# A change to a kernel

A Trainium2 kernel in raw Bass. Each change is traced through the code before it is run; then its result is given, and at the end why.

## The inputs

From the reference program:

~~~python
kernel_name = 'mk_hybrid_d1_jaxref_r4_7a97df'
~~~

The reference program's inputs, by name, type and shape:

~~~text
L0_attn_a_x: float32 [8, 512, 256]
L0_attn_a_c_attn_w: float32 [768, 256]
L0_attn_a_c_attn_b: float32 [768]
L0_attn_a_q2l_w: float32 [32, 16]
L0_attn_a_q2l_b: float32 [32]
L0_attn_a_kv2l_w: float32 [32, 16]
L0_attn_a_kv2l_b: float32 [32]
L0_attn_a_l2o_w: float32 [16, 32]
L0_attn_a_l2o_b: float32 [16]
L0_attn_a_wqk_w: float32 [32, 32]
L0_attn_a_wqk_b: float32 [32]
L0_attn_a_cproj_w: float32 [256, 256]
L0_attn_a_cproj_b: float32 [256]
L0_attn_b_gamma: float32 [256]
L0_attn_b_beta: float32 [256]
L0_attn_b_in_w: float32 [256, 1024]
L0_attn_b_conv_w: float32 [512, 4]
L0_attn_b_conv_b: float32 [512]
L0_attn_b_xproj_w: float32 [512, 96]
L0_attn_b_dt_w: float32 [64, 512]
L0_attn_b_dt_b: float32 [512]
L0_attn_b_A_log: float32 [512, 16]
L0_attn_b_D_skip: float32 [512]
L0_attn_b_conv_w_b: float32 [512, 4]
L0_attn_b_conv_b_b: float32 [512]
L0_attn_b_xproj_w_b: float32 [512, 96]
L0_attn_b_dt_w_b: float32 [64, 512]
L0_attn_b_dt_b_b: float32 [512]
L0_attn_b_A_log_b: float32 [512, 16]
L0_attn_b_D_skip_b: float32 [512]
L0_attn_b_merge_w: float32 [1024, 512]
L0_attn_b_out_w: float32 [512, 256]
L0_ffn_w_gate: float32 [704, 256]
L0_ffn_w_up: float32 [704, 256]
L0_ffn_w_down: float32 [256, 704]
~~~

## The kernel

This version passes the check below. Parts that the changes do not touch are left out, as marked.

~~~python
from contextlib import ExitStack
import numpy as np
import concourse.bass as bass
from concourse import mybir
from concourse.alu_op_type import AluOpType as ALU
ACT = mybir.ActivationFunctionType
AX = mybir.AxisListType
F32 = mybir.dt.float32
BF16 = mybir.dt.bfloat16
I32 = mybir.dt.int32
P = 128
B, T, C = 8, 512, 256
TT = T // P
CK = C // P
H, HD, L = 16, 16, 32
# ... lines 16 to 18 left out
FT = (F + P - 1) // P
FR = F - (FT - 1) * P
FH = F // 2
BLK = 16
DI, DS, DC, DR = 512, 16, 4, 64
DT = DI // P
PAD = DC - 1
# ... lines 26 to 58 stand in the diff
            return ctx.enter_context(nc.sbuf_tensor("sb_" + name, shape, dt))
        def sem(name):
            return ctx.enter_context(nc.semaphore(name))
# ... lines 62 to 68 stand in the diff
        w_lat = [[sb(f"w_lat{w}{r}", [P, CK, HL]) for r in range(2)] for w in range(2)]
        b_lat = sb("b_lat", [P, 2 * 2 * MT])
# ... lines 71 to 82 left out
        w_dt = sb("w_dt", [DR, 2, DI])
        b_dt = sb("b_dt", [P, 2, DT])
        neg_a = sb("neg_a", [P, 2, DT, DS])
        d_skip = sb("d_skip", [P, 2, DT])
# ... lines 87 to 89 left out
        xin = sb("xin", [P, TT, C])
        x = sb("x", [P, TT, C])
        xh = sb("xh", [P, TT, C])
        xT = sb("xT", [P, CK, T])
# ... lines 94 to 96 left out
        ve, rstd, minus_half = sb("ve", [P, TT]), sb("rstd", [P, TT]), sb("minus_half", [P, TT])
        minus_one = sb("minus_one", [P, 1])
# ... lines 99 to 105 stand in the diff
            if start is not None:
                place[0] = start
            n = int(np.prod(shape))
            a = place[0]
            place[0] += n
            assert place[0] <= ARENA, place[0]
            v = arena[0:rows, a:a + n]
            if len(shape) == 2:
                v = v.rearrange("p (a b) -> p a b", b=shape[1])
            if len(shape) == 3:
                v = v.rearrange("p (a b c) -> p a b c", b=shape[1], c=shape[2])
            return v
# ... lines 118 to 130 left out
        sg = area(2, F)
        hh = area(F)
        hq = area(2, F)
# ... lines 134 to 157 stand in the diff
        qk17, bq17 = area(2, 2 * L, rows=17), area(3 * H, rows=17)
        kv2l_a, l2oT, mt17 = area(17, rows=L), area(HD, rows=L), area(HD, rows=17)
        lob = area(HD, rows=1)
# ... lines 161 to 166 stand in the diff
        G = Steps(sem("gpsimd_steps"), known.get("G", {}))
        def col(ap, n):
# ... lines 169 to 175 stand in the diff
            (bq17[HD:HD + 1], d["c_ones"][:, 0:3 * H]),
            (kv2l_a[:, 0:HD], d["kv2l_w"]), (kv2l_a[:, HD:HD + 1], d["kv2l_b"].rearrange("(a b) -> a b", b=1)),
# ... lines 178 to 215 left out
            return rows_gu[:, i * F:i * F + F] if i < 2 * CK else rows_d[:, (i - 2 * CK) * F:(i - 2 * CK) * F + F]
        def spread(scales, i, n):
# ... lines 218 to 223 stand in the diff
            return 6 + t % 2 if t < TT - 1 else 4
# ... lines 225 to 228 left out
        def _(sp):
            sp.sem_inc(s_out, 1)
            sp.wait_ge(V.sem, V.at(0, "cleared"))
# ... lines 232 to 246 stand in the diff
            def chain(b=0):
                v.wait_ge(V.sem, V.now(b))
            def quantize(b, *jobs):
                def own():
                    v.wait_ge(V.sem, V.now(b) - (len(jobs) - 1))
# ... lines 252 to 255 left out
                for src, n, i, _ in jobs:
                    own()
                    v.tensor_scalar(q_s[:, i, 0:n // BLK], q_amax[:, i, 0:n // BLK], 1.0 / 6.0, 1e-12,
                                    ALU.mult, ALU.max).then_inc(V.sem, V.mark())
# ... lines 260 to 286 left out
            def measure(src, b, i, part):
                lo, hi = 2 * part, 2 * part + 2
                chain(b)
                for t in range(lo, hi):
                    v.bn_stats(stats[:, t], src[:, t]).then_inc(V.sem, V.mark())
                chain(b)
                v.tensor_tensor(halves[:, 0, lo:hi], stats[:, lo:hi, 1], stats[:, lo:hi, 4], ALU.add
                                ).then_inc(V.sem, V.mark())
                v.tensor_tensor(halves[:, 1, lo:hi], stats[:, lo:hi, 1], stats[:, lo:hi, 4], ALU.subtract
                                ).then_inc(V.sem, V.mark())
                v.tensor_tensor(halves[:, 2, lo:hi], stats[:, lo:hi, 2], stats[:, lo:hi, 5], ALU.add
                                ).then_inc(V.sem, V.mark())
                chain(b)
                v.tensor_scalar(mean[:, lo:hi], halves[:, 0, lo:hi], 0.5, None, ALU.mult).then_inc(V.sem, V.mark())
                v.scalar_tensor_tensor(halves[:, 3, lo:hi], halves[:, 1, lo:hi], 0.25, halves[:, 1, lo:hi],
                                       ALU.mult, ALU.mult).then_inc(V.sem, V.mark())
                v.tensor_scalar(halves[:, 4, lo:hi], halves[:, 2, lo:hi], 1.0 / C, EPS, ALU.mult, ALU.add
                                ).then_inc(V.sem, V.mark())
                chain(b)
                v.tensor_tensor(ve[:, lo:hi], halves[:, 3, lo:hi], halves[:, 4, lo:hi], ALU.add
                                ).then_inc(V.sem, V.mark("var", i, part))
            def normalize(src, dst, b, i, part):
                v.wait_ge(G.sem, G.at(b, "rstd", i, part))
                for t in range(2 * part, 2 * part + 2):
                    v.tensor_scalar(dst[:, t], src[:, t], mean[:, t:t + 1], rstd[:, t:t + 1],
                                    ALU.subtract, ALU.mult).then_inc(V.sem, V.mark("normed", i, t))
# ... lines 313 to 317 left out
            def ffn(b, f, meanwhile, after):
                def add(t):
                    v.wait_ge(E.sem, E.at(b, "down", f, t))
                    v.tensor_tensor(x[:, t], x[:, t], psum[:, 6, 0:C], ALU.add
                                    ).then_inc(V.sem, V.mark("ffn_out", f, t))
                layernorm(x, ffn_rows[f], b, 1 if f == 0 else 4, 1)
                for t in range(TT):
# ... lines 325 to 333 left out
                    if t + 2 < TT:
                        v.wait_ge(G.sem, G.at(b, "xq", f, t))
# ... lines 336 to 345 left out
            v.memset(w_proj[:, :, :], 0.0).then_inc(V.sem, V.mark())
# ... lines 347 to 352 stand in the diff
            v.tensor_copy(mt17, psum[0:17, 0, 0:HD]).then_inc(V.sem, V.mark("mt17"))
            for i in range(3 * CK):
                if i >= 2:
                    v.wait_ge(G.sem, G.at(0, "wq", i - 2))
                quantize(0, (weight_rows(i), F, i % 2, ("wq", i)))
            v.wait_ge(s_xin, 16)
            for part in range(2):
# ... lines 360 to 367 stand in the diff
                    v.wait_ge(E.sem, E.start(b) if j < 2 else E.at(b, "lat_ps", j))
                    if j >= 2:
                        v.wait_ge(G.sem, G.at(b, "lat", j - 2))
                    v.scalar_tensor_tensor(cs[:, j % 2], psum[:, bank], b_lat[:, (2 * w) * MT + m:(2 * w) * MT + m + 1],
                                           cos[:, :], ALU.add, ALU.mult).then_inc(V.sem, V.mark())
                    v.scalar_tensor_tensor(sn[:, j % 2], psum[:, bank + 1],
                                           b_lat[:, (2 * w + 1) * MT + m:(2 * w + 1) * MT + m + 1],
                                           sin[:, :], ALU.add, ALU.mult).then_inc(V.sem, V.mark("rope", j))
# ... lines 376 to 424 left out
                v.memset(xs[:, :, 0:PAD], 0.0).then_inc(V.sem, V.mark())
                v.memset(xs[:, :, PAD + T:TP], 0.0).then_inc(V.sem, V.mark("padded"))
                chain(b)
                for s in range(2):
                    turns = [(k, 2 * pair + i) for pair in range(DT // 2) for k in range(1, DC) for i in range(2)]
                    for k, m in turns:
# ... lines 431 to 433 left out
                        else:
                            v.wait_ge(V.sem, V.now(b) - 1)
# ... lines 436 to 539 stand in the diff
                    v.tensor_tensor(half[:, j], half[:, j], psum[:, 4 + j % 2], ALU.add).then_inc(V.sem, V.mark("whole", j))
                    chain(b)
                    v.tensor_tensor(yg[:, j], zs[:, j], half[:, j], ALU.mult).then_inc(V.sem, V.mark("yg", j))
                def mixed_in(t):
                    v.wait_ge(G.sem, G.at(b, "residual"))
# ... lines 545 to 554 left out
        def _(g):
            def power(b, i, part):
                w = slice(2 * part, 2 * part + 2)
                g.wait_ge(V.sem, V.at(b, "var", i, part))
                nc.gpsimd.tensor_tensor(rstd[:, w], ve[:, w], minus_half[:, w], ALU.pow
                                        ).then_inc(G.sem, G.mark("rstd", i, part))
            def scale(b, dst, n, i, *name):
                g.wait_ge(V.sem, V.at(b, "grid", *name))
                nc.gpsimd.tensor_tensor(by_block(dst), by_block(qn[i]), spread(q_s, i, n), ALU.mult
                                        ).then_inc(G.sem, G.mark(*name))
            def ffn(b, f):
# ... lines 566 to 570 left out
                for t in range(TT):
# ... lines 572 to 574 left out
                    if t + 2 < TT:
                        scale(b, xq[:, t + 2], C, 2 + t % 2, "xq", f, t + 2)
            for i in range(3 * CK):
# ... lines 578 to 585 stand in the diff
                    g.wait_ge(V.sem, V.at(b, "rope", j))
                    nc.gpsimd.tensor_tensor(lat[w][:, m], cs[:, j % 2], sn[:, j % 2], ALU.add
                                            ).then_inc(G.sem, G.mark("lat", j))
                    nc.gpsimd.memset(qf[:, j * qh:j * qh + qh], 0.0).then_inc(G.sem, G.mark("qf_zero", j))
                nc.gpsimd.memset(beside, 0.0).then_inc(G.sem, G.mark("val_zero"))
                ffn(b, 0)
                for part in range(2):
                    power(b, 2, part)
# ... lines 594 to 617 stand in the diff
            def copy(dst, src, *name):
                nc.scalar.activation(dst, src, ACT.Copy).then_inc(A.sem, A.mark(*name))
# ... lines 620 to 623 left out
            def ffn(b, f):
# ... lines 625 to 629 left out
                for t in range(TT + 1):
# ... lines 631 to 636 left out
                    if t >= 1:
# ... lines 638 to 641 left out
                        copy(hqT[:, q % 2, 0:4], psum[:, 4].rearrange("p (a b) -> p a b", b=P))
                        copy(hqT[:, q % 2, 4], psum[:, 5, 0:P])
# ... lines 644 to 656 stand in the diff
                for r in range(2):
                    for k in range(CK):
                        copy(w_lat[w][r][:, k], psum[:, (1 + 4 * w + 2 * r + k) % 8], "w_lat")
# ... lines 660 to 665 left out
            for k in range(CK):
                for c in range(3):
                    n = min(T, 2 * F - c * T)
                    copy(w_gu[:, k, c * T:c * T + n], psum[:, 3 * k + c, 0:n], "w_gu", k, c)
            a.wait_ge(E.sem, E.at(0, "w_down"))
            for c in range(FT):
# ... lines 672 to 679 stand in the diff
                    for r in range(4):
                        o = L * r
                        nc.scalar.activation(qf[o:o + L, 4 * m + r], psum[o:o + L, m % 2], ACT.Identity,
                                             bias=b_qk[o:o + L, 0:1], scale=SCALE).then_inc(A.sem, A.mark("qf", m))
                for t in range(TT):
                    a.wait_ge(E.sem, E.at(b, "val_ps", t))
                    if t == 0:
                        a.wait_ge(G.sem, G.at(b, "val_zero"))
# ... lines 688 to 695 left out
                for i in range(TT * H // 2):
# ... lines 697 to 701 left out
                    for e in range(2):
                        c = t * H + 2 * g2 + e
                        nc.scalar.activation(pr[:, i % 2, e, 0:kl], psum[:, 2 * (i % 2) + e, 0:kl], ACT.Exp,
                                             bias=nmax[:, c:c + 1], accum_out=esum[:, c:c + 1]
# ... lines 706 to 710 left out
                for k in range(CK):
                    a.wait_ge(E.sem, E.at(b, "hT_ps", k))
                    nc.scalar.activation(xT[:, k], psum[:, k], ACT.Identity, bias=beta[:, k:k + 1],
                                         scale=gamma[:, k:k + 1]).then_inc(A.sem, A.mark("hT", k))
                a.wait_ge(V.sem, V.at(b, "padded"))
                def first_tap(s, m):
                    o = 0 if s == 0 else 2 * PAD
                    nc.scalar.activation(xc[s][:, m], xs[:, m, o:o + T], ACT.Identity, bias=b_conv[:, s, m:m + 1],
                                         scale=w_conv[:, s, m, 0:1]).then_inc(A.sem, A.mark("tap", s, m))
# ... lines 720 to 729 left out
                def silu_conv(s):
                    for m in range(DT):
                        a.wait_ge(V.sem, V.at(b, "conv", s, m))
                        nc.scalar.activation(xc[s][:, m], xc[s][:, m], ACT.Silu).then_inc(A.sem, A.mark("xc", s, m))
# ... lines 734 to 739 left out
                silu_z(2)
# ... lines 741 to 798 stand in the diff
            def accumulate(dst, pairs, *name):
                for i, (lhs, rhs) in enumerate(pairs):
                    mm = pe.matmul(dst, lhs, rhs, start=(i == 0), stop=(i == len(pairs) - 1))
                if name:
                    mm.then_inc(E.sem, E.mark(*name))
            def turn(dst, src, *name):
                mm = pe.transpose(dst, src, ident[0:src.shape[0], 0:src.shape[0]])
                if name:
                    mm.then_inc(E.sem, E.mark(*name))
            def turn_rows(b, which, k):
                if k >= 1:
                    pe.wait_ge(A.sem, A.at(b, "xT", which, k - 1))
# ... lines 811 to 821 left out
            def ffn(b, f, turn_first):
# ... lines 823 to 842 left out
                gate_up(0)
# ... lines 844 to 850 stand in the diff
                            latents(b, j, ("next_lat_ps", j), xT_ready=("xT", "next", CK - 1))
                    pe.wait_ge(G.sem, G.at(b, "hq", f, t))
                    if t >= 1:
                        pe.wait_ge(A.sem, A.at(b, "hqT_sb", f, t - 1))
                    for c in range(FT):
                        M = P if c < FT - 1 else FR
                        turn(psum[0:M, 4 + c // 4, (c % 4) * P:(c % 4) * P + P], hq[:, t % 2, c * P:c * P + M],
# ... lines 858 to 864 stand in the diff
                        pe.wait_ge(V.sem, V.at(b, "ffn_out", f, t - 1))
                    rows = [P] * (FT - 1) + [FR]
                    accumulate(psum[:, 6, 0:C],
# ... lines 868 to 901 left out
            pe.wait_ge(G.sem, G.at(0, "wq", 3 * CK - 1))
# ... lines 903 to 910 left out
            accumulate(psum[0:17, 7, 0:1], [(e16[:, :], ones[:, 0:1])], "set_up")
            pe.wait_ge(V.sem, V.at(0, "normed", "first", TT - 1))
            for k in range(CK):
# ... lines 914 to 921 stand in the diff
                        if 2 <= j < 2 * MT:
# ... lines 923 to 925 left out
                    if m >= 1:
                        q = m - 1
                        pe.wait_ge(G.sem, G.at(b, "lat", 2 * q))
# ... lines 929 to 937 left out
                def score(i):
# ... lines 939 to 945 left out
                    for e in range(2):
# ... lines 947 to 950 left out
                        mm = pe.matmul(dst[:, t * P:kl], identb[:, :], maskb[:, :], start=False, stop=True)
                    mm.then_inc(E.sem, E.mark("score", i))
                def mix(t, g4):
# ... lines 954 to 957 left out
                    for k in range(t + 1):
                        for r in range(4):
                            h = 4 * g4 + r
                            mm = pe.matmul(psum[L * r:L * r + L, 6 + t % 2, g4 * P:g4 * P + P],
# ... lines 962 to 1008 left out
                for m in range(DT):
                    accumulate(psum[:, 2 + m], [(w_in[:, k, m * P:m * P + P], xT[:, k]) for k in range(CK)], "xs_ps", m)
# ... lines 1011 to 1060 stand in the diff
                    accumulate(psum[:, 4 + j % 2],
                               [(w_merge[:, k, j * P:j * P + P], ycat[:, k]) for k in range(DT, 2 * DT)], "merged", j)
                pe.wait_ge(V.sem, V.at(b, "yg", DT - 1))
# ... lines 1064 to 1070 left out
        return {"V": V.table(), "A": A.table(), "E": E.table(), "G": G.table()}
def constants():
    bf16 = mybir.dt.np(BF16)
# ... lines 1074 to 1089 stand in the diff
def kernel(**inputs):
    import concourse.bacc as bacc
# ... lines 1092 to 1098 left out
    known = {}
    for _ in range(2):
# ... lines 1101 to 1104 left out
        known = hybrid_block(nc, known, d, out)
    result = run_bass_kernel_spmd(nc, [{"in_" + n: a for n, a in data.items()}], core_ids=[0])
    return result.results[0]["out_x"]
~~~

## The check

Each version is built for the chip and then run in the instruction-level simulator with its race detector on. The run must end, and the outputs must be finite and agree with the reference within bounds. A version can fail by a data race, a semaphore race, a deadlock, NaN or inf, wrong values, a read of memory that it has not written, or a refusal by the build. The simulator fills memory that was never written with NaN and refuses most reads of bytes that still belong to an earlier tile.

## Change 1, to the kernel above

~~~diff
--- before.py
+++ after.py
@@ -26,33 +26,36 @@
 TP = T + 2 * PAD
 XD = DR + 2 * DS
 EPS = 1e-5
-LATE_START, LATE_END = (2, 8), (6, 12)
-NORM_AT = (2, 6)
+NP, NQ = 2 * DT, DS // 2
+SLOTS = 4
+NORM_AT = ((5, 2), (6, 2))
 SCALE = float(L) ** -0.5
 NEG = -1e30
 MAGIC = 1.5 * 2.0 ** 22
 EXPONENT = 0x7F800000
+LEAST, MOST = -1e-30, 3e38
 TIE = 1.0 + 2.0 ** -22
 class Steps:
     def __init__(self, sem, known):
         self.sem, self.known = sem, known
-        self.n = self.before = 0
+        self.n = self.b = 0
         self.names = {}
     def mark(self, *name):
         self.n += 1
         if name:
-            self.names[name] = self.n
+            self.names[(self.b,) + name] = self.n
         return 1
-    def loop(self):
-        self.before = self.n
+    def batch(self, b):
+        self.b = b
+        self.names[(b, "start")] = self.n
     def at(self, b, *name):
-        return b * self.known.get("per", 1) + self.known.get(name, 1)
+        return self.known.get((b,) + name, 1)
     def start(self, b):
-        return b * self.known.get("per", 1) + self.known.get("before", 1)
+        return self.known.get((b, "start"), 1)
     def now(self, b=0):
-        return b * self.known.get("per", 1) + self.n
+        return self.n
     def table(self):
-        return {**self.names, "per": self.n - self.before, "before": self.before}
+        return self.names
 def hybrid_block(nc, known, d, out):
     with ExitStack() as ctx:
         def sb(name, shape, dt=F32):
@@ -62,7 +65,6 @@
         ident = sb("ident", [P, P])
         identb = sb("identb", [P, P], BF16)
         maskb = sb("maskb", [P, P], BF16)
-        sel = sb("sel", [96, 2 * DS, P], BF16)
         cos, sin = sb("cos", [P, T]), sb("sin", [P, T])
         ones = sb("ones", [1, P])
         e16 = sb("e16", [1, 17])
@@ -99,7 +101,7 @@
         nmax, esum, einv = sb("nmax", [P, TT * H]), sb("esum", [P, TT * H]), sb("einv", [P, TT * H])
         NB = F // BLK
         q_amax, q_s, q_r = sb("q_amax", [P, 4, NB]), sb("q_s", [P, 4, NB]), sb("q_r", [P, 4, NB])
-        ARENA = 24800
+        ARENA = 25700
         arena = sb("arena", [P, ARENA])
         place = [0]
         def area(*shape, start=None, rows=P):
@@ -134,24 +136,16 @@
         hqT = area(2, FT, P)
         ffn_rows, ffn_xT = [xh, area(TT, C)], [xT, area(CK, T)]
         xs = area(DT, TP, start=0)
-        dt = [area(DT, T), xs.rearrange("p a b -> p (a b)")[:, 0:DT * T].rearrange("p (a b) -> p a b", b=T)]
-        u = area(DT, T)
+        half = arena[:, 0:DT * T].rearrange("p (a b) -> p a b", b=T)
+        u, dt = area(2, T), area(2, T)
+        soft = area(4, T)
+        yg = soft
         ycat = area(2 * DT, T)
         zs = area(DT, T)
-        dA = area(2, DT, T)
-        dBu = area(3, DT, T)
-        bs = area(2, T)
-        xds = [dBu[0:XD, 2, 2], dBu[0:XD, 2, 3]]
-        spls = [area(T // 2, rows=96).bitcast(BF16), area(T // 2, rows=96).bitcast(BF16)]
-        parts, part2 = dBu[0:96, 2, 0, 0:T // 2].bitcast(BF16), dBu[0:96, 2, 0, T // 2:T].bitcast(BF16)
-        rest = dBu[0:96, 2, 1]
-        sp_e, sp_l, sp_w = dA[:, 0], dA[:, 1], dBu[:, 0]
-        late_e = xT
-        late_w = xh.rearrange("p a c -> p (a c)").rearrange("p (a t) -> p a t", t=T)
-        late_l = xin.rearrange("p a c -> p (a c)").rearrange("p (a t) -> p a t", t=T)
+        bc = [area(2, 2, T) for _ in range(SLOTS)]
+        dBu = [area(2, T) for _ in range(SLOTS)]
+        xds = [area(T, rows=XD), area(T, rows=XD)]
         xc = [ycat[:, 0:DT], ycat[:, DT:2 * DT]]
-        yg = u
-        half = dt[0]
         wat = area(3 * H, C, start=4200, rows=HD)
         rows_gu = area(2 * F * CK)
         rows_d = area(CK * F)
@@ -161,6 +155,8 @@
         a_log = area(2, DT * DS)
         psum = ctx.enter_context(nc.psum_tensor("banks", [P, 8, T], F32))
         s_w, s_xin, s_out = sem("weights_loaded"), sem("x_loaded"), sem("out_stored")
+        s_rows = [sem("b_c_rows_stored_0"), sem("b_c_rows_stored_1")]
+        s_bc = [sem(f"b_c_spread_{i}") for i in range(SLOTS)]
         V = Steps(sem("vector_steps"), known.get("V", {}))
         A = Steps(sem("scalar_steps"), known.get("A", {}))
         E = Steps(sem("tensor_steps"), known.get("E", {}))
@@ -169,7 +165,7 @@
             return ap.rearrange("(a p) -> p a", p=n)
         loads = [
             (ident[:, :], d["c_ident"]), (identb[:, :], d["c_identb"]), (maskb[:, :], d["c_mask"]),
-            (sel[:, :, :], d["c_sel"]), (cos[:, :], d["c_cos"]), (sin[:, :], d["c_sin"]),
+            (cos[:, :], d["c_cos"]), (sin[:, :], d["c_sin"]),
             (ones[:, :], d["c_ones"]), (e16[:, :], d["c_e16"]),
             (wat, d["c_attn_w"].rearrange("(s j) c -> j s c", j=HD)),
             (bq17[0:HD], d["c_attn_b"].rearrange("(s j) -> j s", j=HD)),
@@ -218,6 +214,7 @@
             return scales[:, i, 0:n // BLK].unsqueeze(2).to_broadcast([P, n // BLK, BLK])
         x_dram = d["x"].rearrange("b (t p) c -> b p t c", p=P)
         out_dram = out.rearrange("b (t p) c -> b p t c", p=P)
+        rows_bc = nc.dram_tensor("rows_bc", (B, 2, 2 * DS, T), F32, kind="Internal").ap()
         def lat_bank(j):
             return 2 - 2 * j if j < 2 else 2 + 2 * ((j - 1) % 3)
         def einv_bank(t):
@@ -232,15 +229,26 @@
             for dst, src in loads:
                 sp.dma_start(dst, src, allow_slow_non_contiguous=True).then_inc(s_w, 16)
             sp.dma_start(xin[:, :, :], x_dram[0]).then_inc(s_xin, 16)
-            with sp.Fori(0, B - 1) as b:
-                sp.wait_ge(V.sem, V.at(b, "dt", 1, 1))
-                sp.dma_start(xin[:, :, :], x_dram[b + 1]).then_inc(s_xin, 16)
+            def spread_rows(b, load_next):
+                for s in range(2):
+                    sp.wait_ge(A.sem, A.at(b, "xd", s))
+                    sp.dma_start(rows_bc[b, s], xds[s][DR:XD]).then_inc(s_rows[s], 16)
+                for k in range(NP * NQ):
+                    p, q = divmod(k, NQ)
+                    s = p // DT
+                    if p % DT == 0 and q == 0:
+                        sp.wait_ge(s_rows[s], b * 16 + 16)
+                    if k >= SLOTS:
+                        sp.wait_ge(V.sem, V.at(b, "hc", k - SLOTS))
+                    rows = rows_bc[b, s].rearrange("(c n) t -> c n t", n=DS)[:, 2 * q:2 * q + 2]
+                    sp.dma_start(bc[k % SLOTS], rows.unsqueeze(0).to_broadcast([P, 2, 2, T])
+                                 ).then_inc(s_bc[k % SLOTS], 16)
+                    if k == SLOTS and load_next:
+                        sp.dma_start(xin[:, :, :], x_dram[b + 1]).then_inc(s_xin, 16)
+            for b in range(B):
+                spread_rows(b, b + 1 < B)
                 sp.wait_ge(V.sem, V.at(b, "ffn_out", 1, TT - 1))
                 sp.dma_start(out_dram[b], x[:, :, :]).then_inc(s_out, 16)
-            sp.wait_ge(V.sem, V.at(B - 1, "dt", 1, 1))
-            sp.dma_start(xin[:, :, :], x_dram[B - 1]).then_inc(s_xin, 16)
-            sp.wait_ge(V.sem, V.at(B - 1, "ffn_out", 1, TT - 1))
-            sp.dma_start(out_dram[B - 1], x[:, :, :]).then_inc(s_out, 16)
             sp.wait_ge(s_out, 16 * B + 1)
         @block.vector
         def _(v):
@@ -347,6 +355,9 @@
             v.memset(minus_one[:, :], -1.0).then_inc(V.sem, V.mark())
             v.memset(minus_half[:, :], -0.5).then_inc(V.sem, V.mark("cleared"))
             v.wait_ge(s_w, LOADED)
+            v.wait_ge(A.sem, A.at(0, "rates"))
+            v.tensor_scalar(neg_a[:, :, :, :], neg_a[:, :, :, :], -1.0, LEAST, ALU.mult, ALU.min
+                            ).then_inc(V.sem, V.mark("neg_a"))
             v.tensor_scalar(qk17[:, :, L:2 * L:2], qk17[:, :, 1:L:2], -1.0, None, ALU.mult).then_inc(V.sem, V.mark())
             v.tensor_copy(qk17[:, :, L + 1:2 * L:2], qk17[:, :, 0:L:2]).then_inc(V.sem, V.mark("qk17"))
             v.wait_ge(E.sem, E.at(0, "mt17"))
@@ -360,8 +371,8 @@
                 layernorm(xin, xh, 0, "first", part)
             v.wait_ge(A.sem, A.at(0, "set_up"))
             v.wait_ge(E.sem, E.at(0, "set_up"))
-            V.loop()
-            with v.Fori(0, B) as b:
+            for b in range(B):
+                V.batch(b)
                 for j in range(2 * MT):
                     m, w = j // 2, j % 2
                     bank = lat_bank(j)
@@ -436,104 +447,35 @@
                         v.scalar_tensor_tensor(xc[s][:, m], xs[:, m, o:o + T], w_conv[:, s, m, k:k + 1],
                                                xc[s][:, m], ALU.mult, ALU.add
                                                ).then_inc(V.sem, V.mark("conv", s, m) if k == DC - 1 else V.mark())
-                def pre_dt(s):
-                    for m in range(DT):
-                        v.wait_ge(E.sem, E.at(b, "dt_ps", s, m))
-                        v.tensor_scalar(dt[s][:, m], psum[:, 4 * (1 - s) + m], b_dt[:, s, m:m + 1], None, ALU.add
-                                        ).then_inc(V.sem, V.mark("a", s, m))
-                def split(s):
-                    lo, hi = DR, XD
-                    xd, spl = xds[s], spls[s]
-                    v.wait_ge(A.sem, A.at(b, "xd", s))
-                    v.tensor_copy(parts[lo:hi], xd[lo:hi]).then_inc(V.sem, V.mark())
+                def make_ycat(p):
+                    s, m = divmod(p, DT)
+                    v.wait_ge(E.sem, E.at(b, "summed", p * NQ + NQ - 1))
+                    v.scalar_tensor_tensor(ycat[:, p], ycat[:, p], d_skip[:, s, m:m + 1], psum[:, 4 + p % 2],
+                                           ALU.mult, ALU.add).then_inc(V.sem, V.mark("ycat", p))
+                for k in range(NP * NQ):
+                    p, q = divmod(k, NQ)
+                    s = p // DT
+                    v.wait_ge(A.sem, A.at(b, "dA", k))
+                    v.wait_ge(G.sem, G.at(b, "dBu", k))
+                    states = psum[:, 2 * (k % 2):2 * (k % 2) + 2]
+                    a2 = states.rearrange("p e t -> p (e t)")
+                    b2 = dBu[k % SLOTS].rearrange("p e t -> p (e t)")
+                    if s == 1:
+                        a2, b2 = a2[:, ::-1], b2[:, ::-1]
+                    v.tensor_tensor_scan(a2, a2, b2, 0.0, ALU.mult, ALU.add).then_inc(V.sem, V.mark("scan", k))
                     chain(b)
-                    v.tensor_tensor(rest[lo:hi], xd[lo:hi], parts[lo:hi], ALU.subtract).then_inc(V.sem, V.mark())
-                    v.tensor_copy(spl[0:2 * DS], parts[lo:hi]).then_inc(V.sem, V.mark())
-                    chain(b)
-                    v.tensor_copy(part2[lo:hi], rest[lo:hi]).then_inc(V.sem, V.mark())
-                    chain(b)
-                    v.tensor_tensor(rest[lo:hi], rest[lo:hi], part2[lo:hi], ALU.subtract).then_inc(V.sem, V.mark())
-                    v.tensor_copy(spl[2 * DS:4 * DS], part2[lo:hi]).then_inc(V.sem, V.mark())
-                    chain(b)
-                    v.tensor_copy(spl[4 * DS:6 * DS], rest[lo:hi]).then_inc(V.sem, V.mark("split", s))
-                    chain(b)
-                pre_dt(0)
-                split(0)
-                for m in range(DT):
-                    v.wait_ge(A.sem, A.at(b, "e", m))
-                    v.tensor_scalar(sp_w[:, m], sp_e[:, m], 1.0, 1.0, ALU.add, ALU.subtract).then_inc(V.sem, V.mark())
-                    if m >= 1:
-                        v.wait_ge(V.sem, V.now(b) - 1)
-                        v.tensor_tensor(sp_w[:, m - 1], sp_e[:, m - 1], sp_w[:, m - 1], ALU.subtract
-                                        ).then_inc(V.sem, V.mark())
-                chain(b)
-                v.tensor_tensor(sp_w[:, DT - 1], sp_e[:, DT - 1], sp_w[:, DT - 1], ALU.subtract
-                                ).then_inc(V.sem, V.mark())
-                for m in range(DT + 1):
-                    if m < DT:
-                        v.wait_ge(A.sem, A.at(b, "ln", m))
-                        v.scalar_tensor_tensor(sp_l[:, m], dt[0][:, m], 0.0, sp_l[:, m], ALU.max, ALU.add
-                                               ).then_inc(V.sem, V.mark())
-                    if m >= 1:
-                        v.wait_ge(V.sem, V.now(b) - (1 if m < DT else 0))
-                        v.tensor_tensor(dt[0][:, m - 1], sp_l[:, m - 1], sp_w[:, m - 1], ALU.add
-                                        ).then_inc(V.sem, V.mark("dt", 0, m - 1))
-                chain(b)
-                def late_softplus(q):
-                    half = dt[1][:, 2 * q:2 * q + 2]
-                    v.wait_ge(A.sem, A.at(b, "late_l", q))
-                    v.scalar_tensor_tensor(late_l, half, 0.0, late_l, ALU.max, ALU.add).then_inc(V.sem, V.mark())
-                    chain(b)
-                    v.wait_ge(G.sem, G.at(b, "late_diff", q))
-                    v.tensor_tensor(half, late_l, late_e[:, :, :], ALU.add).then_inc(V.sem, V.mark("dt", 1, q))
-                    chain(b)
-                def clear_edge(s, i):
-                    edge = 0 if s == 0 else T - 1
-                    v.memset(dA[:, i, :, edge:edge + 1], 0.0).then_inc(V.sem, V.mark("edge", s, i))
-                def make_u(s):
-                    v.tensor_tensor(u, dt[s], xc[s], ALU.mult).then_inc(V.sem, V.mark("u", s))
-                def make_ycat(s):
-                    v.wait_ge(E.sem, E.at(b, "summed", s, DS - 1))
-                    for m in range(DT):
-                        v.scalar_tensor_tensor(ycat[:, s * DT + m], xc[s][:, m], d_skip[:, s, m:m + 1], psum[:, m],
-                                               ALU.mult, ALU.add).then_inc(V.sem, V.mark("ycat", s, m))
-                clear_edge(0, 0)
-                clear_edge(0, 1)
-                make_u(0)
-                pre_dt(1)
-                split(1)
-                for s in range(2):
-                    for n in range(DS):
-                        j = s * DS + n
-                        v.wait_ge(G.sem, G.at(b, "dBu", s, n))
-                        if j == DS - 1:
-                            clear_edge(1, 0)
-                            make_u(1)
-                        v.wait_ge(A.sem, A.at(b, "dA", s, n))
-                        a2 = dA[:, n % 2].rearrange("p a t -> p (a t)")
-                        b2 = dBu[:, j % 3].rearrange("p a t -> p (a t)")
-                        if s == 1:
-                            a2, b2 = a2[:, ::-1], b2[:, ::-1]
-                        v.tensor_tensor_scan(b2, a2, b2, 0.0, ALU.mult, ALU.add
-                                             ).then_inc(V.sem, V.mark("scan", s, n))
-                        chain(b)
-                        if j == DS - 1:
-                            clear_edge(1, 1)
-                        v.wait_ge(E.sem, E.at(b, "wide_c", s, n))
-                        v.tensor_tensor(dBu[:, j % 3], dBu[:, j % 3],
-                                        psum[:, 5 + n % 2].unsqueeze(1).to_broadcast([P, DT, T]),
-                                        ALU.mult).then_inc(V.sem, V.mark("hc", s, n))
-                        if s == 0 and n in LATE_END:
-                            late_softplus(LATE_END.index(n))
-                        if j == DS:
-                            make_ycat(0)
-                        if s == 1 and n in NORM_AT:
-                            if n == NORM_AT[0]:
-                                v.wait_ge(s_xin, b * 16 + 32)
-                            measure(xin, b, 0, NORM_AT.index(n))
-                        if s == 1 and n - 2 in NORM_AT:
-                            normalize(xin, xh, b, 0, NORM_AT.index(n - 2))
-                make_ycat(1)
+                    v.tensor_tensor(dBu[k % SLOTS], states, bc[k % SLOTS][:, 1], ALU.mult
+                                    ).then_inc(V.sem, V.mark("hc", k))
+                    if q == 1 and p >= 1:
+                        make_ycat(p - 1)
+                    if (p, q) in NORM_AT and b + 1 < B:
+                        part = NORM_AT.index((p, q))
+                        if part == 0:
+                            v.wait_ge(s_xin, b * 16 + 32)
+                        measure(xin, b, 0, part)
+                    if (p, q - 2) in NORM_AT and b + 1 < B:
+                        normalize(xin, xh, b, 0, NORM_AT.index((p, q - 2)))
+                make_ycat(NP - 1)
                 for j in range(DT):
                     v.wait_ge(E.sem, E.at(b, "merged", j))
                     v.wait_ge(A.sem, A.at(b, "half_merged", j))
@@ -578,8 +520,8 @@
                 scale(0, weight_rows(i), F, i % 2, "wq", i)
             power(0, "first", 0)
             power(0, "first", 1)
-            G.loop()
-            with g.Fori(0, B) as b:
+            for b in range(B):
+                G.batch(b)
                 qh, beside = H // (2 * MT), val.rearrange("p t (h o) -> p t h o", o=2 * HD)[:, :, :, HD:2 * HD]
                 for j in range(2 * MT):
                     m, w = j // 2, j % 2
@@ -594,24 +536,51 @@
                     power(b, 3, part)
                 g.wait_ge(V.sem, V.at(b, "normed", 2, TT - 1))
                 nc.gpsimd.tensor_tensor(x[:, :, :], x[:, :, :], xh[:, :, :], ALU.add).then_inc(G.sem, G.mark("residual"))
-                for s in range(2):
-                    g.wait_ge(V.sem, V.at(b, "u", s))
-                    for n in range(DS):
-                        g.wait_ge(A.sem, A.at(b, "bs", s, n))
-                        j = s * DS + n
-                        if j >= 3:
-                            g.wait_ge(E.sem, E.at(b, "summed", *divmod(j - 3, DS)))
-                        if j == 2:
-                            g.wait_ge(V.sem, V.at(b, "split", 1))
-                        nc.gpsimd.tensor_tensor(dBu[:, j % 3], u, bs[:, n % 2].unsqueeze(1).to_broadcast([P, DT, T]),
-                                                ALU.mult).then_inc(G.sem, G.mark("dBu", s, n))
-                        if s == 1 and n - 1 in NORM_AT:
-                            power(b, 0, NORM_AT.index(n - 1))
-                        if s == 0 and n in LATE_END:
-                            q = LATE_END.index(n)
-                            g.wait_ge(A.sem, A.at(b, "late_w", q))
-                            nc.gpsimd.tensor_tensor(late_e[:, :, :], late_e[:, :, :], late_w, ALU.subtract
-                                                    ).then_inc(G.sem, G.mark("late_diff", q))
+                def soft_sum(p):
+                    g.wait_ge(A.sem, A.at(b, "soft_ln", p))
+                    nc.gpsimd.tensor_tensor(soft[:, 1], soft[:, 1], soft[:, 3], ALU.add
+                                            ).then_inc(G.sem, G.mark("soft_sum", p))
+                def soft_rest(p):
+                    g.wait_ge(A.sem, A.at(b, "soft_back", p))
+                    nc.gpsimd.tensor_tensor(soft[:, 0], soft[:, 0], soft[:, 2], ALU.subtract
+                                            ).then_inc(G.sem, G.mark("soft_rest", p))
+                def make_dt(p):
+                    if p >= 2:
+                        g.wait_ge(A.sem, A.at(b, "dA", (p - 2) * NQ + NQ - 1))
+                    g.wait_ge(G.sem, G.now(b))
+                    nc.gpsimd.tensor_tensor(dt[:, p % 2], soft[:, 0], soft[:, 1], ALU.add
+                                            ).then_inc(G.sem, G.mark("dt", p))
+                def make_u(p):
+                    edge = 0 if p < DT else T - 1
+                    g.wait_ge(G.sem, G.at(b, "dt", p))
+                    nc.gpsimd.tensor_tensor(u[:, p % 2], dt[:, p % 2], ycat[:, p], ALU.mult
+                                            ).then_inc(G.sem, G.mark("u", p))
+                    g.wait_ge(G.sem, G.now(b))
+                    nc.gpsimd.memset(dt[:, p % 2, edge:edge + 1], MOST).then_inc(G.sem, G.mark("edge", p))
+                soft_sum(0)
+                soft_rest(0)
+                make_dt(0)
+                make_u(0)
+                for k in range(NP * NQ):
+                    p, q = divmod(k, NQ)
+                    g.wait_ge(s_bc[k % SLOTS], b * (16 * NP * NQ // SLOTS) + 16 * (k // SLOTS + 1))
+                    if k >= SLOTS:
+                        g.wait_ge(E.sem, E.at(b, "summed", k - SLOTS))
+                    if q == 0:
+                        g.wait_ge(G.sem, G.at(b, "u", p))
+                    nc.gpsimd.tensor_tensor(dBu[k % SLOTS], u[:, p % 2].unsqueeze(1).to_broadcast([P, 2, T]),
+                                            bc[k % SLOTS][:, 0], ALU.mult).then_inc(G.sem, G.mark("dBu", k))
+                    if p + 1 < NP:
+                        if q == 2:
+                            soft_sum(p + 1)
+                        if q == 3:
+                            soft_rest(p + 1)
+                        if q == 4:
+                            make_dt(p + 1)
+                        if q == 5:
+                            make_u(p + 1)
+                    if (p, q - 1) in NORM_AT and b + 1 < B:
+                        power(b, 0, NORM_AT.index((p, q - 1)))
                 ffn(b, 1)
         @block.scalar
         def _(a):
@@ -644,13 +613,11 @@
                         copy(hqT[0:FR, q % 2, 5], psum[0:FR, 5, P:2 * P], "hqT_sb", f, q)
                         if q + 2 < TT:
                             turned_x(q + 2)
-                        if f == 1 and q == TT - 2:
+                        if f == 1 and q == TT - 2 and b + 1 < B:
                             take_rows(b, "next")
             a.wait_ge(s_w, LOADED)
             nc.scalar.activation(neg_a[:, :, :, :].rearrange("p s a n -> p (s a n)"),
-                                 a_log.rearrange("p s n -> p (s n)"), ACT.Exp).then_inc(A.sem, A.mark())
-            a.wait_ge(A.sem, A.now())
-            nc.scalar.activation(neg_a[:, :, :, :], neg_a[:, :, :, :], ACT.Copy, scale=-1.0).then_inc(A.sem, A.mark())
+                                 a_log.rearrange("p s n -> p (s n)"), ACT.Exp).then_inc(A.sem, A.mark("rates"))
             nc.scalar.activation(b_qk[:, :], b_qk[:, :], ACT.Copy, scale=SCALE).then_inc(A.sem, A.mark())
             a.wait_ge(E.sem, E.at(0, "w_lat"))
             for w in range(2):
@@ -672,8 +639,8 @@
                 M = P if c < FT - 1 else FR
                 copy(w_down[0:M, c], psum[0:M, c // 2, (c % 2) * C:(c % 2) * C + C], "set_up")
             take_rows(0, "first")
-            A.loop()
-            with a.Fori(0, B) as b:
+            for b in range(B):
+                A.batch(b)
                 for m in range(MT):
                     a.wait_ge(G.sem, G.at(b, "qf_zero", 2 * m + 1))
                     a.wait_ge(E.sem, E.at(b, "qf_ps", m))
@@ -741,58 +708,64 @@
                 silu_z(3)
                 take_xd(0)
                 silu_conv(1)
-                for m in range(DT):
-                    a.wait_ge(V.sem, V.at(b, "a", 0, m))
-                    nc.scalar.activation(sp_e[:, m], dt[0][:, m], ACT.Abs).then_inc(A.sem, A.mark())
-                    a.wait_ge(A.sem, A.now(b))
-                    nc.scalar.activation(sp_e[:, m], sp_e[:, m], ACT.Exp, scale=-1.0).then_inc(A.sem, A.mark("e", m))
                 take_xd(1)
-                a.wait_ge(A.sem, A.now(b) - 1)
-                for m in range(DT):
-                    nc.scalar.activation(sp_l[:, m], sp_e[:, m], ACT.Ln, bias=1.0).then_inc(A.sem, A.mark("ln", m))
-                def late_softplus(q, step):
-                    half = dt[1][:, 2 * q:2 * q + 2]
-                    a.wait_ge(A.sem, A.now(b))
-                    if step == 0:
-                        if q == 0:
-                            a.wait_ge(V.sem, V.at(b, "a", 1, DT - 1))
-                        else:
-                            a.wait_ge(V.sem, V.at(b, "dt", 1, q - 1))
-                        nc.scalar.activation(late_e[:, :, :], half, ACT.Abs).then_inc(A.sem, A.mark())
-                        a.wait_ge(A.sem, A.now(b))
-                        nc.scalar.activation(late_e[:, :, :], late_e[:, :, :], ACT.Exp, scale=-1.0
-                                             ).then_inc(A.sem, A.mark())
-                    if step == 1:
-                        nc.scalar.activation(late_w, late_e[:, :, :], ACT.Identity, bias=1.0).then_inc(A.sem, A.mark())
-                    if step == 2:
-                        nc.scalar.activation(late_l, late_w, ACT.Ln).then_inc(A.sem, A.mark("late_l", q))
-                    if step == 3:
-                        nc.scalar.activation(late_w, late_w, ACT.Identity, bias=minus_one[:, :]
-                                             ).then_inc(A.sem, A.mark("late_w", q))
+                nc.scalar.preload_act_table_set("natural_log_exp_and_others")
+                def soft_in(p):
+                    s, m = divmod(p, DT)
+                    a.wait_ge(E.sem, E.at(b, "dt_ps", p))
+                    if p >= 1:
+                        a.wait_ge(G.sem, G.at(b, "dt", p - 1))
+                    nc.scalar.activation(soft[:, 0], psum[:, 6], ACT.Abs, bias=b_dt[:, s, m:m + 1]
+                                         ).then_inc(A.sem, A.mark("soft_abs", p))
+                    nc.scalar.activation(soft[:, 1], psum[:, 6], ACT.Relu, bias=b_dt[:, s, m:m + 1]
+                                         ).then_inc(A.sem, A.mark("soft_relu", p))
+                def soft_exp(p):
+                    a.wait_ge(A.sem, A.at(b, "soft_abs", p))
+                    nc.scalar.activation(soft[:, 0], soft[:, 0], ACT.Exp, scale=-1.0
+                                         ).then_inc(A.sem, A.mark("soft_exp", p))
+                def soft_one(p):
+                    a.wait_ge(A.sem, A.at(b, "soft_exp", p))
+                    nc.scalar.activation(soft[:, 2], soft[:, 0], ACT.Identity, bias=1.0
+                                         ).then_inc(A.sem, A.mark("soft_one", p))
+                def soft_ln(p):
+                    a.wait_ge(A.sem, A.at(b, "soft_one", p))
+                    nc.scalar.activation(soft[:, 3], soft[:, 2], ACT.Ln).then_inc(A.sem, A.mark("soft_ln", p))
+                def soft_back(p):
+                    a.wait_ge(A.sem, A.at(b, "soft_ln", p))
+                    nc.scalar.activation(soft[:, 2], soft[:, 2], ACT.Identity, bias=minus_one[:, :]
+                                         ).then_inc(A.sem, A.mark("soft_back", p))
                 def take_half(i):
                     a.wait_ge(E.sem, E.at(b, "half_merge", i))
                     copy(half[:, i], psum[:, 7], "half_merged", i)
-                a.wait_ge(V.sem, V.at(b, "edge", 0, 0))
-                for s in range(2):
-                    for n in range(DS):
-                        a.wait_ge(E.sem, E.at(b, "wide_b", s, n))
-                        if s * DS + n >= 2:
-                            a.wait_ge(G.sem, G.at(b, "dBu", *divmod(s * DS + n - 2, DS)))
-                        copy(bs[:, n % 2], psum[:, 4], "bs", s, n)
-                        if n < 2:
-                            a.wait_ge(V.sem, V.at(b, "edge", s, n))
-                        if n >= 2:
-                            a.wait_ge(V.sem, V.at(b, "scan", s, n - 2))
-                        o = 1 if s == 0 else 0
-                        for m in range(DT):
-                            nc.scalar.activation(dA[:, n % 2, m, o:o + T - 1], dt[s][:, m, o:o + T - 1], ACT.Exp,
-                                                 scale=neg_a[:, s, m, n:n + 1]).then_inc(A.sem, A.mark("dA", s, n))
-                        for q, first in enumerate(LATE_START):
-                            if s == 0 and first <= n < first + 4:
-                                late_softplus(q, n - first)
-                        if s == 1 and n >= DT and n % DT == 0:
-                            take_half(n // DT - 1)
-                take_half(DT - 1)
+                soft_in(0)
+                soft_exp(0)
+                soft_one(0)
+                soft_ln(0)
+                soft_back(0)
+                for k in range(NP * NQ):
+                    p, q = divmod(k, NQ)
+                    s, m = divmod(p, DT)
+                    if q == 0:
+                        a.wait_ge(G.sem, G.at(b, "edge", p))
+                    if k >= 2:
+                        a.wait_ge(V.sem, V.at(b, "hc", k - 2))
+                    for e in range(2):
+                        n = 2 * q + e
+                        nc.scalar.activation(psum[:, 2 * (k % 2) + e], dt[:, p % 2], ACT.Exp,
+                                             scale=neg_a[:, s, m, n:n + 1]).then_inc(A.sem, A.mark("dA", k))
+                    if p + 1 < NP:
+                        if q == 0:
+                            soft_in(p + 1)
+                        if q == 1:
+                            soft_exp(p + 1)
+                            soft_one(p + 1)
+                        if q == 2:
+                            soft_ln(p + 1)
+                        if q == 3:
+                            soft_back(p + 1)
+                    i = k - DT * NQ - 4
+                    if i > 0 and i % 4 == 3 and i // 4 < DT:
+                        take_half(i // 4)
                 ffn(b, 1)
         @block.tensor
         def _(pe):
@@ -844,7 +817,7 @@
                 for t in range(TT):
                     if t + 1 < TT:
                         gate_up(t + 1)
-                    elif f == 1:
+                    elif f == 1 and b + 1 < B:
                         turn_rows(b, "next", 1)
                         pe.wait_ge(V.sem, V.at(b, "h", f, t))
                         for j in range(2):
@@ -858,7 +831,7 @@
                              *(("hqT", f, t) if c == FT - 1 else ()))
                     if t + 2 < TT:
                         turn_x(t + 2)
-                    if f == 1 and t == TT - 2:
+                    if f == 1 and t == TT - 2 and b + 1 < B:
                         turn_rows(b, "next", 0)
                     pe.wait_ge(A.sem, A.at(b, "hqT_sb", f, t))
                     if t >= 1:
@@ -914,8 +887,8 @@
                 turn_rows(0, "first", k)
             for j in range(2):
                 latents(0, j, ("first_lat_ps", j), xT_ready=("xT", "first", CK - 1))
-            E.loop()
-            with pe.Fori(0, B) as b:
+            for b in range(B):
+                E.batch(b)
                 pe.wait_ge(V.sem, V.start(b))
                 for m in range(MT + 1):
                     for j in (2 * m, 2 * m + 1):
@@ -1011,50 +984,39 @@
                 for j in range(DT):
                     accumulate(psum[:, (6 + j) % 8],
                                [(w_in[:, k, DI + j * P:DI + j * P + P], xT[:, k]) for k in range(CK)], "z_ps", j)
+                def make_dt(p):
+                    s, m = divmod(p, DT)
+                    pe.wait_ge(A.sem, A.at(b, "xd", s))
+                    if p >= 1:
+                        pe.wait_ge(A.sem, A.at(b, "soft_relu", p - 1))
+                    accumulate(psum[:, 6], [(w_dt[:, s, m * P:m * P + P], xds[s][0:DR])], "dt_ps", p)
                 for s in range(2):
                     pe.wait_ge(A.sem, A.at(b, "xc", s, DT - 1))
                     accumulate(psum[0:XD, 2 + s], [(w_x[:, s, k], xc[s][:, k]) for k in range(DT)], "xd_ps", s)
-                    pe.wait_ge(A.sem, A.at(b, "xd", s))
-                    for m in range(DT):
-                        accumulate(psum[:, 4 * (1 - s) + m], [(w_dt[:, s, m * P:m * P + P], xds[s][0:DR])],
-                                   "dt_ps", s, m)
-                pe.wait_ge(V.sem, V.at(b, "split", 0))
-                def widen_b(j):
-                    s, n = divmod(j, DS)
-                    if j >= 1:
-                        pe.wait_ge(A.sem, A.at(b, "bs", *divmod(j - 1, DS)))
-                    pe.matmul(psum[:, 4], sel[:, n], spls[s], start=True, stop=True
-                              ).then_inc(E.sem, E.mark("wide_b", s, n))
-                widen_b(0)
-                for j in range(2 * DS + 1):
-                    if j + 1 < 2 * DS:
-                        widen_b(j + 1)
-                    if j < 2 * DS:
-                        s, n = divmod(j, DS)
-                        if j >= 2:
-                            pe.wait_ge(V.sem, V.at(b, "hc", *divmod(j - 2, DS)))
-                        pe.matmul(psum[:, 5 + j % 2], sel[:, DS + n], spls[s], start=True, stop=True
-                                  ).then_inc(E.sem, E.mark("wide_c", s, n))
-                    if j > DS:
-                        i, k = divmod(j - DS - 1, DT)
-                        if j == DS + 1:
-                            pe.wait_ge(V.sem, V.at(b, "ycat", 0, DT - 1))
+                    if s == 0:
+                        make_dt(0)
+                for j in range(NP * NQ):
+                    p, q = divmod(j, NQ)
+                    if q == 0 and p + 1 < NP:
+                        make_dt(p + 1)
+                    if q == 0 and p >= 2:
+                        pe.wait_ge(V.sem, V.at(b, "ycat", p - 2))
+                    pe.wait_ge(V.sem, V.at(b, "hc", j))
+                    for e in range(2):
+                        mm = pe.matmul(psum[:, 4 + p % 2], ident[:, :], dBu[j % SLOTS][:, e],
+                                       start=(q == 0 and e == 0), stop=(q == NQ - 1 and e == 1))
+                    mm.then_inc(E.sem, E.mark("summed", j))
+                    i, k = divmod(j - DT * NQ - 4, DT)
+                    if 0 <= i < DT:
+                        if i == 0 and k == 0:
+                            pe.wait_ge(V.sem, V.at(b, "ycat", DT - 1))
                         if i >= 1 and k == 0:
                             pe.wait_ge(A.sem, A.at(b, "half_merged", i - 1))
                         mm = pe.matmul(psum[:, 7], w_merge[:, k, i * P:i * P + P], ycat[:, k],
                                        start=(k == 0), stop=(k == DT - 1))
                         if k == DT - 1:
                             mm.then_inc(E.sem, E.mark("half_merge", i))
-                    if j >= 1:
-                        s, n = divmod(j - 1, DS)
-                        pe.wait_ge(V.sem, V.at(b, "hc", s, n))
-                        if j - 1 == DS:
-                            pe.wait_ge(V.sem, V.at(b, "ycat", 0, DT - 1))
-                        for m in range(DT):
-                            mm = pe.matmul(psum[:, m], ident[:, :], dBu[:, (j - 1) % 3, m],
-                                           start=(n == 0), stop=(n == DS - 1))
-                        mm.then_inc(E.sem, E.mark("summed", s, n))
-                pe.wait_ge(V.sem, V.at(b, "ycat", 1, DT - 1))
+                pe.wait_ge(V.sem, V.at(b, "ycat", NP - 1))
                 for j in range(DT):
                     if j >= 2:
                         pe.wait_ge(V.sem, V.at(b, "whole", j - 2))
@@ -1074,16 +1036,12 @@
     rates = 1.0 / 10000.0 ** (np.arange(0, L, 2, dtype=np.float32) / np.float32(L))
     angle = np.outer(np.arange(T, dtype=np.float32), rates.astype(np.float32)).astype(np.float32)
     tile4 = lambda a: np.ascontiguousarray(np.tile(np.repeat(a, 2, axis=-1).T, (P // L, 1)).astype(np.float32))
-    sel = np.zeros((3, 2 * DS, 2 * DS, P), np.float32)
-    for r in range(2 * DS):
-        sel[:, r, r, :] = 1.0
     e16 = np.zeros((1, 17), np.float32)
     e16[0, 16] = 1.0
     return {
         "c_ident": np.eye(P, dtype=np.float32),
         "c_identb": np.eye(P, dtype=np.float32).astype(bf16),
         "c_mask": (np.triu(np.ones((P, P), np.float32), 1) * np.float32(NEG)).astype(bf16),
-        "c_sel": sel.reshape(96, 2 * DS, P).astype(bf16),
         "c_cos": tile4(np.cos(angle)), "c_sin": tile4(np.sin(angle)),
         "c_ones": np.ones((1, P), np.float32), "c_e16": e16,
     }
~~~

### Trace

1. The diff in order.
- Constants: NP=8, NQ=8, SLOTS=4, so 64 steps k per batch; NORM_AT becomes (p,q) pairs; LEAST and MOST are new.
- `Steps`: names are keyed by batch and every count is absolute.
- `sel`, `c_sel` and `split` go; ARENA is 25700; new areas `u`, `dt`, `soft`, `bc`, `dBu`, `xds`, with `half` over `xs` and `yg` over `soft`.
- New semaphores `s_rows[2]`, `s_bc[4]`; DRAM `rows_bc`; SP spreads B/C rows by DMA.
- Vector: `neg_a` is made here; loop over k with the scan in PSUM banks 0-3.
- GpSimd: softplus tail, `dt`, `u`, edge, `dBu`.
- Scalar: softplus head, dA into PSUM, `take_half`.
- Tensor: `dt_ps` bank 6, `summed` banks 4/5, half merge bank 7; "next" work skipped in the last batch.

2. Space. `xs` 4·518=2072; `u` to 3096; `dt` 4120; `soft` 6168; `ycat` 10264; `zs` 12312; four `bc` of 2048 to 20504; four `dBu` of 1024 to 24600; two `xds` to 25624, within 25700. The arena grows 3600 bytes per partition and `sel` returned 32·128·2=8192. It fits.

3. Counters. `for b in range(B)` unrolls, `mark` stores `(b,)+name`, and `start(b)` is the count at batch entry. E.start(b) therefore includes the previous batch's `next_lat_ps`. Setup names sit under b=0, and setup waits use 0. Python ints work in expressions such as `b * 16 + 32`. Sound.

4. SP rows. Can a spread read stale DRAM? The store waits `A.at(b,"xd",s)`, and the first read of each s waits `s_rows[s]` at b·16+16. One store per s per batch makes that exact. Rows 64:96 viewed as (c n) give c=0 B and c=1 C, matching the old selection order. Destination [P,2,2,512] matches a source broadcast by step 0, which the Trainium skill's DMA page allows for a source.

5. `s_bc` counting. Slot k%4 gets 16 increments of 16 per batch, 256. GpSimd waits b·256+16·(k//4+1): k=0 gives 16, k=63 gives 256. Could two DMAs on one slot overlap and blur the count, as that DMA page warns? DMA k waits `hc` k-4; `hc` k-4 follows the scan that waited `dBu` k-4, which waited the earlier DMA. Across batches SP waits `ffn_out`. Never two in flight. The same chain covers both readers of `bc`: GpSimd's `[:, 0]` and Vector's `[:, 1]`.

6. dBu slots. GpSimd writes k after `summed` k-4; the scan reads; `chain(b)`; `hc` overwrites; PE reads after `hc`. Closed by those waits.

7. PSUM operands. The scan takes a2 from PSUM and b2 from SBUF, and `hc` takes states and `bc`; each has one PSUM input, within the PSUM page's rule. GpSimd touches none. Bank map: k even 0-1, odd 2-3; Scalar's write of k waits `hc` k-2, so it uses the pair opposite to Vector's. `summed` uses 4+p%2; Vector reads bank 4+p%2 in `make_ycat(p)` while PE works on the other, and PE's p+2 waits `ycat` p. Bank 6 waits `soft_relu` p-1. Bank 7 waits `half_merged`. On entry, `xd_ps` in 2 and 3 is drained by Scalar before its own dA; `z_ps` in 6,7,0,1 is drained by `silu_z(3)` before `take_xd(0)`, and `make_dt(0)` waits `xd` 0. No conflict.

8. Softplus buffers. Abs and relu go to soft 0 and 1; exp waits abs; one waits exp; ln waits one; back waits ln. GpSimd's sum waits ln, and rest waits back. `make_dt` waits `G.now`. `soft_in(p+1)` waits G `dt` p, after every GpSimd read of soft for p. The formula relu+ln(w)+(e-(w-1)) equals the removed one.

9. `dt`, `u`, edge. Could `u` see MOST? `u` waits dt, then `G.now` is waited, then the memset. Could dA see dt without the edge? Scalar waits `edge` p at q=0. Rewriting slot p%2 waits dA (p-2)·8+7, the later of its two marks. `u` reuse is behind `make_dt`'s `G.now`, which covers the earlier `dBu` reads. `ycat[:, p]` is overwritten only after `summed`, which follows `u`.

10. Edge values. neg_a ≤ -1e-30, times 3e38 is at most -3e8, and exp gives 0; a larger rate reaches -inf inside the affine, and the scalar page gives exp(-inf)=0. So the concatenated pair of scans resets at t=0, and reversed at T-1 of each e. The `rates` wait precedes the Vector rewrite; Scalar's first dA follows `edge`, whose chain passes far later Vector marks.

11. Deadlock trial. First: dA 0 and 1 have no `hc` wait; GpSimd `dBu` 0-2 need only DMAs and `u` 0. At GpSimd (p,2) `soft_sum(p+1)` needs `soft_ln`, issued by Scalar after dA (p,2), which needs `hc` (p,0): `dBu` (p,0) is already issued. (p,3) is the same with `hc` (p,1). PE at q=0 waits `soft_relu` p, issued a pixel-block earlier. Half merge: k=39, i=3, `take_half(0)` waits PE j=39, which needs `hc` 39, needing dA 39 (issued just before) and `dBu` 39 (`summed` 35). PE j=40 then waits `half_merged` 0. Last is k=51, i=15, block 3, PE j=51. PE j=36 waits `ycat` 3, made at Vector k=33. No cycle.

12. Step 11's "block" means p; the conclusion stands. Norm: Vector measures at (5,2), GpSimd powers at (5,3), Vector normalizes at (5,4); likewise p=6. `s_xin` b·16+32 matches the reload issued at k=4, and the last batch skips reload, measure, power and "next" turns together on every engine.

13. Overlays. `half` over `xs`: first written at k=39, after `ycat` 3, hence after all conv. `yg` over `soft`: written after `ycat` 7; the next batch's `soft_in(0)` follows a later PE mark. The bodies of `take_xd`, the FFN and attention are left out; printed orderings put `xd` after FFN 0 through the normalization and projection chain.

14. Weighing. The riskiest new access is the repeated DMA into `bc`; `V.at(b, "hc", k - SLOTS)` closes it. `preload_act_table_set` is a new builder call whose set name the scalar page lists; its acceptance cannot be traced further. No fault was met, so the forecast is a pass.

Verdict before the run: it passes the check (chance of passing: 77 in 100).

### Result

The version produced NaN or inf.

~~~text
NonfiniteError: dt.float32@sb_arena_set+3096:[[25700, 128], [1, 512]]_scaled_and_biased has 128 nonfinite elements, 0.1953125%
~~~

## Trying a fix

The message names the scaled and biased input of an activation that reads `dt[:, 0]`: `xs` and `u` end at 3096, the row is 512 wide, and 25700 is the arena's pitch. Its 128 nonfinite elements are one per partition, 128 of 65536. That is the edge column, where GpSimd's `memset` puts `MOST`. Scalar's `dA` activation multiplies it by `neg_a` before `Exp`. With `MOST` at 3e38, any rate larger in magnitude than about 1.13 overflows fp32 to -inf. Step 10 saw that product but relied on exp(-inf) being 0; the check refuses it. The change introduced the value in `LEAST, MOST = -1e-30, 3e38`. The product must stay finite for large rates and still drive `Exp` to 0 at `LEAST`. The constant serves both edges, 0 and T - 1.

~~~diff
--- before.py
+++ after.py
@@ -34,5 +34,5 @@
 MAGIC = 1.5 * 2.0 ** 22
 EXPONENT = 0x7F800000
-LEAST, MOST = -1e-30, 3e38
+LEAST, MOST = -1e-30, 1e33
 TIE = 1.0 + 2.0 ** -22
 class Steps:
~~~

At `LEAST` the product is -1e3, whose exponential is below the least fp32 subnormal, so the scan still resets. Rates up to about 3.4e5 in magnitude keep the product finite. No wait, count or area changes. The failure came at one of the first reads of `dt`, so the scans, the half merge and the next batches remain unproved, and a race or a wrong value could still lie there. The traced orderings favour a pass. Chance of passing: 79 in 100.

The patched version produced NaN or inf.

~~~text
NonfiniteError: dt.float32@sb_arena_set+3096:[[25700, 128], [1, 512]]_scaled_and_biased has 128 nonfinite elements, 0.1953125%
~~~

### A second try, on top of the first

The first cause named the right column, but its patch fell short: a smaller `MOST` leaves the same 128 elements of `dt[:, 0]` nonfinite. With 1e33 the product overflows only for rates above about 3.4e5, so the drawn rates likely exceed that in some `n`. Rates come from `Exp` of `a_log`, and no one constant is safe for all: near the largest fp32 rate `MOST` must be about 1, while at `LEAST` it must exceed 1e32. The reset must therefore not pass through `neg_a`. The patch drops the planted value and both constants; `dA` covers the 511 columns beside the edge, as the removed code did, and Scalar writes zero into the edge of each bank. Its marks carry the name `dA`, so the scan's wait covers them. Scalar now waits `dt` p instead of `edge` p.

~~~diff
--- before.py
+++ after.py
@@ -34,5 +34,4 @@
 MAGIC = 1.5 * 2.0 ** 22
 EXPONENT = 0x7F800000
-LEAST, MOST = -1e-30, 1e33
 TIE = 1.0 + 2.0 ** -22
 class Steps:
@@ -357,5 +356,5 @@
             v.wait_ge(s_w, LOADED)
             v.wait_ge(A.sem, A.at(0, "rates"))
-            v.tensor_scalar(neg_a[:, :, :, :], neg_a[:, :, :, :], -1.0, LEAST, ALU.mult, ALU.min
+            v.tensor_scalar(neg_a[:, :, :, :], neg_a[:, :, :, :], -1.0, None, ALU.mult
                             ).then_inc(V.sem, V.mark("neg_a"))
             v.tensor_scalar(qk17[:, :, L:2 * L:2], qk17[:, :, 1:L:2], -1.0, None, ALU.mult).then_inc(V.sem, V.mark())
@@ -552,10 +551,7 @@
                                             ).then_inc(G.sem, G.mark("dt", p))
                 def make_u(p):
-                    edge = 0 if p < DT else T - 1
                     g.wait_ge(G.sem, G.at(b, "dt", p))
                     nc.gpsimd.tensor_tensor(u[:, p % 2], dt[:, p % 2], ycat[:, p], ALU.mult
                                             ).then_inc(G.sem, G.mark("u", p))
-                    g.wait_ge(G.sem, G.now(b))
-                    nc.gpsimd.memset(dt[:, p % 2, edge:edge + 1], MOST).then_inc(G.sem, G.mark("edge", p))
                 soft_sum(0)
                 soft_rest(0)
@@ -747,10 +743,13 @@
                     s, m = divmod(p, DT)
                     if q == 0:
-                        a.wait_ge(G.sem, G.at(b, "edge", p))
+                        a.wait_ge(G.sem, G.at(b, "dt", p))
                     if k >= 2:
                         a.wait_ge(V.sem, V.at(b, "hc", k - 2))
+                    o, edge = (1, 0) if s == 0 else (0, T - 1)
                     for e in range(2):
                         n = 2 * q + e
-                        nc.scalar.activation(psum[:, 2 * (k % 2) + e], dt[:, p % 2], ACT.Exp,
+                        nc.scalar.activation(psum[:, 2 * (k % 2) + e, edge:edge + 1], minus_one[:, :], ACT.Copy,
+                                             scale=0.0).then_inc(A.sem, A.mark("dA", k))
+                        nc.scalar.activation(psum[:, 2 * (k % 2) + e, o:o + T - 1], dt[:, p % 2, o:o + T - 1], ACT.Exp,
                                              scale=neg_a[:, s, m, n:n + 1]).then_inc(A.sem, A.mark("dA", k))
                     if p + 1 < NP:
~~~

Nothing is multiplied by a planted constant now, so the edge cannot overflow, and the scan still meets a zero at each reset. `make_dt` waits on the last `dA` mark and on GpSimd's own count, which covers the read by `u`. The new risks are the one-column PSUM write and the weaker `dt` wait, which follows the same chain through `xd`. Faults later in the loop, not yet reached, weigh most, as does the unprinted data. Chance of passing: 72 in 100.

The patched version passed the check.

The pass shows that `dA` no longer meets a nonfinite product, and it supports the edge as the source. It keeps the edge from overflowing whatever the rate, while the other columns still multiply `dt` by the rate as before the change, and it gives up `MOST` and the `LEAST` clamp for two one-column writes per k.

"The reset must therefore not pass through `neg_a`" holds only if every fp32 rate must be served. A `LEAST` of larger magnitude widens the range that a constant can cover. "The failure came at one of the first reads" is unproved: any even p reads slot 0. The size of the drawn rates was a guess: with 1e33, an overflow of all 128 edge elements in one activation needs a rate above about 3.4e5 in every partition.

## Why change 1 failed

The deciding rule, that a nonfinite intermediate fails, comes from the message; the check lists "NaN or inf" without saying where. Before the change no planted value met a rate: `clear_edge` put 0.0 straight into `dA`, and the `Exp` activation left that column out.

The two failing runs differ only in `MOST`, and both report one element per partition, as a planted column would give. The product has an upper bound, the fp32 limit, and a lower one, since exp must still give 0 at the smallest rate. The first try moved `MOST` alone, which the bound at `LEAST` let down only to about 1e32. The patched version separates the reset from the rate, so neither bound applies. The rates in `a_log` are not printed.

On a chip the ScalarE page of the Trainium skill states that exp maps -Inf after the affine to 0, as measured. The reset would therefore hold, and only the checker objects; this version was not run on a chip.

The trace in hindsight. Step 10 stopped short at "a larger rate reaches -inf inside the affine, and the scalar page gives exp(-inf)=0". The overflow was seen, then closed by the chip's special result. It was assumed that an infinity which exp removes is harmless to the check, whose text lists "NaN or inf" as a failure without limiting that to the outputs. A rate of merely 2 overflows with 3e38, which makes the event likely rather than exotic.

Step 14's "No fault was met" is false for the same reason. It ranked the broadcast DMA into `bc` as the riskiest access, while the sentinel constant deserved that place.

Step 11's "pixel-block" is a meaningless phrase. The mark that PE waits on, `soft_relu` p, is set by the activation that Scalar issues at q=0 of the preceding p (before the loop for p=0), so its conclusion holds. Step 12's gloss that "block" means p does not fit step 11's "block 3", which is the merge index of `take_half(3)`; k=51 lies in p=6.

The counts and areas of steps 2 and 5 recount correctly, and the patched version, which keeps them, passed.

To carry over. When a change plants a huge sentinel that a later scale multiplies, bound the product at both extremes of the scale: large enough to force the intended limit, yet finite in fp32, because this check rejects an infinity even where exp turns it into 0. Where the range of the scale is unknown, write the intended result directly instead.
